# A change to a kernel

A Trainium2 kernel in raw Bass. Each change is traced through the code before it is run; then its result is given, and at the end why.

## The inputs

From the reference program:

~~~python
kernel_name = 'mk_adj_preln_d2_adj_r2_f0a128'
~~~

The reference program's inputs, by name, type and shape:

~~~text
x: float32 [3327, 256]
adj: float32 [3327, 3327]
L0_gnn_W1: float32 [256, 64]
L0_gnn_W2: float32 [64, 64]
L0_gnn_W3: float32 [256, 64]
L0_gnn_U1: float32 [2, 256, 256]
L0_gnn_U2: float32 [2, 256, 256]
L0_gnn_U3: float32 [2, 256, 256]
L0_gnn_gamma: float32 [256]
L0_gnn_beta: float32 [256]
L1_gnn_W_sa: float32 [256, 256]
L1_gnn_a_sa: float32 [1, 512]
L1_gnn_W_gcnb: float32 [256, 256]
L1_gnn_b_gcnb: float32 [256]
L1_gnn_Wa: float32 [1, 512]
L1_gnn_ba: float32 [1]
L1_gnn_Wb: float32 [1, 512]
L1_gnn_bb: float32 [1]
~~~

## The kernel

This version passes the check below.

~~~python
from contextlib import ExitStack
import numpy as np
import concourse.bass as bass
from concourse import mybir
F32 = mybir.dt.float32
U8 = mybir.dt.uint8
I8 = mybir.dt.int8
I32 = mybir.dt.int32
ALU = mybir.AluOpType
ACT = mybir.ActivationFunctionType
AX = mybir.AxisListType.X
P = 128
N = 3327
NT = -(-N // P)
NP = NT * P
D = 256
DA = 64
W = D + 2
WH = D + 4
HALF = NT // 2
LC = 512
NL = -(-N // LC)
AC = -(-NT // 4)
PAIRS = NT // 2
P_NUC = 0.9
LN_EPS = 1e-5
CLIP = 1e-12
SIG_MIN = -87.0
FLOOR = (1.0 - P_NUC) * 0.999 / N
SPAN = 1.01 / FLOOR
COARSE = (3, 5)
HALVINGS = (8, 11)
MORE_ROUNDS = (1, 3)
EXACT_STEPS = 42
EXACT_ROUNDS = 4
FILL = ((4,) * 7, (4,) * 8)
ROW_MAX_AT = 1
TAKE = ((1,) * 10, (1,) * 11)
SLACK = 4e-6
def chunk_base(step):
    return (NT, NT + 8 * NT, NT + 18 * NT)[step]
def build(nc, x, adj_t, w1t, w2, w3, u_all, wh, wg, rows, gate_bias, out):
    V = nc.vector
    with ExitStack() as ctx:
        def sb(name, shape, dt=F32):
            return ctx.enter_context(nc.sbuf_tensor(name, shape, dt))
        def ps(name, shape):
            return ctx.enter_context(nc.psum_tensor(name, shape, F32))
        def sem(name):
            return ctx.enter_context(nc.semaphore(name))
        xs = sb("xs", [P, NT * W])
        fb = sb("fb", [P, NT * 2 * D])
        xa = sb("xa", [P, NT * W])
        kq = [sb(f"kq{s}", [P, NP]) for s in range(2)]
        e_buf = [sb(f"e{i}", [P, NP]) for i in range(2)]
        a_buf = sb("a_buf", [P, NP])
        ring = sb("ring", [P, 2, HALF * P])
        tr = [sb(f"tr{i}", [P, 4 * P]) for i in range(2)]
        junk = sb("junk", [P, NP], U8)
        junk_act = sb("junk_act", [P, NP], I8)
        stage = sb("stage", [P, 6 * D])
        ident = sb("ident", [P, P])
        ones = sb("ones", [P, P])
        w_left = sb("w_left", [P, 2 * P])
        wqk = sb("wqk", [P, 2 * P])
        w1t_sb = sb("w1t_sb", [DA, D])
        w2_sb = sb("w2_sb", [DA, DA])
        q_st = [sb(f"q_st{i}", [DA, P]) for i in range(2)]
        neg_max = [sb(f"neg_max{i}", [P, 1]) for i in range(2)]
        z = [sb(f"z{i}", [P, 1]) for i in range(2)]
        inv_kept = [sb(f"inv_kept{i}", [P, 1]) for i in range(2)]
        inv_sum = sb("inv_sum", [P, 2])
        inv_sums = sb("inv_sums", [P, 2 * NT])
        col_sums = sb("col_sums", [P, NT])
        col_part = sb("col_part", [P, NT])
        tgt = sb("tgt", [P, 2])
        c_mid = [sb(f"c_mid{i}", [P, 1]) for i in range(2)]
        c_bias = sb("c_bias", [P, 1])
        c_off = sb("c_off", [P, 1])
        c_tgt = sb("c_tgt", [P, 1])
        c_relu = sb("c_relu", [P, 1])
        c_sign = sb("c_sign", [P, 1])
        c_sum = sb("c_sum", [P, 1])
        c_step = sb("c_step", [P, 1])
        lo = sb("lo", [P, 1])
        hi = sb("hi", [P, 1])
        mid = sb("mid", [P, 1])
        wid = sb("wid", [P, 1])
        inc = sb("inc", [P, 1])
        mass = sb("mass", [P, 1])
        above = sb("above", [P, 1])
        top8 = sb("top8", [P, 8])
        cum8 = sb("cum8", [P, 8])
        tau = sb("tau", [P, 1])
        kept = sb("kept", [P, 1])
        bad = sb("bad", [P, 2])
        flag = sb("flag", [P, 32])
        flag_t = sb("flag_t", [P, 32])
        flag_i = sb("flag_i", [P, 1], I32)
        bst = [sb(f"bst{i}", [P, 6]) for i in range(2)]
        mv = sb("mv", [P, 4])
        mvs = sb("mvs", [P, 2 * NT])
        std = sb("std", [P, NT])
        rstd = sb("rstd", [P, NT])
        shift = sb("shift", [P, NT])
        hb = sb("hb", [P, 3 * NT])
        n_w = sb("n_w", [P, 4])
        gate = sb("gate", [P, 4])
        den = sb("den", [P, 1])
        gb_sb = sb("gb_sb", [P, 2])
        x1 = fb[:, 0:NT * D]
        slb = fb[:, NT * D:NT * D + NP]
        hh = xa
        u_sb = kq[0][:, 0:6 * 2 * D]
        flat_ring = ring[:, :, :].rearrange("p a b -> p (a b)")
        wh_sb = flat_ring[:, 0:2 * WH]
        wg_sb = flat_ring[:, 2 * WH:2 * WH + 2 * W]
        rows_sb = flat_ring[:, 2 * WH + 2 * W:2 * WH + 2 * W + 5 * D]
        gamma, beta, a_left, a_right, b_gcn = (rows_sb[:, i * D:(i + 1) * D] for i in range(5))
        ts_st = stage[:, 0:D]
        work = stage[:, 2 * D:3 * D]
        work2 = stage[:, 3 * D:4 * D]
        out_st = [stage[:, 4 * D:5 * D], stage[:, 5 * D:6 * D]]
        bank_l = [ps(f"bank_l{i}", [P, LC]) for i in range(3)]
        bank_t = [ps(f"bank_t{i}", [P, LC]) for i in range(2)]
        bank_xa = ps("bank_xa", [P, LC])
        bank_s = ps("bank_s", [P, LC])
        bank_m = ps("bank_m", [P, LC])
        chunk_bank = [*bank_t, *bank_l, *bank_t, *bank_t[::-1], bank_t[1]]
        x_in = sem("x_in")
        w_in = sem("w_in")
        wqk_in = sem("wqk_in")
        u_in = sem("u_in")
        late_in = sem("late_in")
        const_ready = sem("const_ready")
        stats_ready = sem("stats_ready")
        std_ready = sem("std_ready")
        rstd_ready = sem("rstd_ready")
        h_ready = sem("h_ready")
        w12_done = sem("w12_done")
        w12_ready = sem("w12_ready")
        tr_done = sem("tr_done")
        tr_ready = sem("tr_ready")
        tr_used = sem("tr_used")
        kq_ready = sem("kq_ready")
        q_in = [sem(f"q_in{i}") for i in range(2)]
        l_done = sem("l_done")
        l_copied = sem("l_copied")
        max_ready = sem("max_ready")
        coarse_ready = sem("coarse_ready")
        a_ready = sem("a_ready")
        xa_ready = sem("xa_ready")
        adj_in = [sem(f"adj_in{i}") for i in range(2)]
        adj_used = sem("adj_used")
        adj_added = sem("adj_added")
        xb_ready = sem("xb_ready")
        inv_ready = sem("inv_ready")
        s_ready = sem("s_ready")
        y_ready = sem("y_ready")
        staged = sem("staged")
        w_left_ready = sem("w_left_ready")
        sl_ready = sem("sl_ready")
        hh_ready = sem("hh_ready")
        full_in = [sem(f"full_in{i}") for i in range(2)]
        score_ready = sem("score_ready")
        score_exp = sem("score_exp")
        et_ready = sem("et_ready")
        ts_done = sem("ts_done")
        ts_ready = sem("ts_ready")
        att_done = sem("att_done")
        gate_arg = sem("gate_arg")
        gate_exp = sem("gate_exp")
        comb_ready = sem("comb_ready")
        comb_exp = sem("comb_exp")
        out_ready = sem("out_ready")
        out_sent = [sem(f"out_sent{i}") for i in range(2)]
        block = ctx.enter_context(nc.Block())
        def steps(eng, iteration):
            iteration(0, 0, True, False, True)
            with eng.Fori(0, PAIRS - 1) as pr:
                iteration(2 * pr + 1, 1, True, True, True)
                iteration(2 * pr + 2, 0, True, True, True)
            iteration(NT - 1, 1, True, True, False)
            iteration(NT, 0, False, True, False)
        @block.sync
        def _(sp):
            for u in range(2):
                sp.sem_inc(out_sent[u], 16)
            for from_one in (kq_ready, xa_ready, a_ready, y_ready, hh_ready, sl_ready, ts_ready):
                sp.sem_inc(from_one, 1)
            sp.dma_start(x1, x).then_inc(x_in, 16)
            sp.dma_start(w1t_sb[:, :], w1t).then_inc(w_in, 16)
            sp.dma_start(w2_sb[:, :], w2).then_inc(w_in, 16)
            for c in range(2):
                sp.dma_start(wqk[:, c * P:c * P + DA], w3[c * P:(c + 1) * P, :]).then_inc(wqk_in, 16)
            def load_q(step, k, par):
                sp.dma_start(q_st[par][:, :], kq[step][DA:P, bass.ds(k * P, P)]).then_inc(q_in[par], 16)
            def load_adj(step, k):
                for half in range(2):
                    piece = 2 * (step * NT + k) + half
                    sp.wait_ge(adj_used, piece + 1)
                    if step == 0:
                        sp.wait_ge(adj_added, piece + 1)
                    sp.dma_start(ring[:, half, :], adj_t[bass.ds(2 * k + half, 1), :, :].rearrange(
                        "a p n -> (a p) n")).then_inc(adj_in[half], 16)
            for step in range(2):
                sp.wait_ge(kq_ready, 1 + (step + 1) * NT)
                load_q(step, 0, 0)
                load_q(step, 1, 1)
                if step == 1:
                    sp.wait_ge(adj_added, 2 * NT + 2)
                    sp.wait_ge(l_done, NL * NT)
                    sp.dma_start(u_sb, u_all).then_inc(u_in, 16)
                with sp.Fori(0, PAIRS - 1) as pr:
                    for u in range(2):
                        sp.wait_ge(l_done, NL * (step * NT + 2 * pr + u + 1))
                        load_q(step, 2 * pr + u + 2, u)
                        load_adj(step, 2 * pr + u)
                for u in range(2):
                    load_adj(step, NT - 2 + u)
            sp.wait_ge(adj_used, 4 * NT + 2)
            sp.wait_ge(y_ready, 1 + NT)
            sp.dma_start(wh_sb, wh).then_inc(late_in, 16)
            sp.dma_start(wg_sb, wg).then_inc(late_in, 16)
            sp.dma_start(rows_sb, rows).then_inc(late_in, 16)
            sp.dma_start(gb_sb[:, :], gate_bias).then_inc(late_in, 16)
            sp.dma_start(x1, x).then_inc(x_in, 16)
            def load_full(k, par):
                for half in range(2):
                    sp.dma_start(e_buf[par][:, half * HALF * P:(half + 1) * HALF * P],
                                 adj_t[bass.ds(2 * k + half, 1), :, :].rearrange("a p n -> (a p) n")
                                 ).then_inc(full_in[par], 16)
            def store(k, par):
                sp.wait_ge(out_ready, k + 1)
                sp.dma_start(out[bass.ds(k * P, P), :], out_st[par]).then_inc(out_sent[par], 16)
            sp.wait_ge(a_ready, 1 + 2 * NT)
            sp.wait_ge(tr_ready, chunk_base(2) + 2)
            load_full(0, 0)
            load_full(1, 1)
            with sp.Fori(0, PAIRS - 1) as pr:
                for u in range(2):
                    sp.wait_ge(et_ready, 2 * pr + u + 1)
                    sp.wait_ge(ts_done, 2 * pr + u + 1)
                    load_full(2 * pr + u + 2, u)
                    store(2 * pr + u, u)
            store(NT - 2, 0)
            sp.wait_ge(out_ready, NT)
            sp.dma_start(out[(NT - 1) * P:N, :], out_st[1][0:N - (NT - 1) * P, :]).then_inc(out_sent[1], 16)
            for u in range(2):
                sp.wait_ge(out_sent[u], 16 + 16 * PAIRS)
        @block.gpsimd
        def _(pool):
            nc.gpsimd.memset(ident[:, :], 0.0)
            nc.gpsimd.memset(ones[:, :], 1.0)
            nc.gpsimd.memset(flag[:, :], 0.0)
            nc.gpsimd.memset(col_sums[:, :], 1.0)
            for e in e_buf:
                nc.gpsimd.memset(e[:, N:NP], 0.0)
            for rows_with_ones in (xs, xa):
                cols = rows_with_ones[:, :].rearrange("p (k w) -> p k w", w=W)
                nc.gpsimd.memset(cols[:, :, D:W], 1.0)
            pool.drain()
            nc.gpsimd.affine_select(out=ident[:, :], in_=ident[:, :], compare_op=ALU.not_equal, fill=1.0,
                                    base=0, pattern=[[-1, P]], channel_multiplier=1)
            pool.drain().then_inc(const_ready, 1)
            pool.wait_ge(xb_ready, 1)
            pool.wait_ge(xa_ready, 1 + NT)
            with pool.Fori(0, NT) as k:
                pool.wait_ge(tr_done, chunk_base(1) + 10 * k)
                nc.gpsimd.tensor_copy(stage[:, 0:2 * D], fb[:, bass.ds(k * 2 * D, 2 * D)])
                nc.gpsimd.tensor_copy(stage[:, 4 * D:5 * D], xa[:, bass.ds(k * W, D)])
                pool.drain().then_inc(staged, 1)
        @block.tensor
        def _(pe):
            mm = nc.tensor.matmul
            pe.sem_inc(adj_used, 2)
            pe.sem_inc(tr_used, 2)
            pe.sem_inc(att_done, 2)
            pe.wait_ge(const_ready, 1)
            pe.wait_ge(w_in, 32)
            for c in range(2):
                last = mm(bank_m[:, c * DA:(c + 1) * DA], w1t_sb[:, c * P:(c + 1) * P], w2_sb[:, :],
                          start=True, stop=True)
            last.then_inc(w12_done, 1)
            pe.wait_ge(w12_ready, 1)
            pe.wait_ge(wqk_in, 32)
            def transpose_blocks(bank, blocks):
                for b, source in enumerate(blocks):
                    last = nc.tensor.transpose(bank[:, b * P:(b + 1) * P], source, ident[:, :])
                last.then_inc(tr_done, 1)
            def transpose_chunk(g, par, blocks):
                pe.wait_ge(tr_ready, g + 1)
                transpose_blocks(bank_t[par], blocks)
            def use_chunk(g, par, products):
                pe.wait_ge(tr_ready, g + 3)
                for o, b, other, start, stop in products:
                    last = mm(o, tr[par][:, b * P:(b + 1) * P], other, start=start, stop=stop)
                last.then_inc(tr_used, 1)
            def two_blocks(rows):
                return rows[:, 0:P], rows[:, P:2 * P]
            def project_kq(g, par, m):
                pe.wait_ge(tr_ready, g + 3)
                pe.wait_ge(kq_ready, 1 + m)
                for c in range(2):
                    last = mm(bank_m[:, 0:P], wqk[:, c * P:(c + 1) * P], tr[par][:, c * P:(c + 1) * P],
                              start=(c == 0), stop=(c == 1))
                last.then_inc(tr_used, 1)
            def first_kq(k, par, begins, ends, ahead):
                if begins:
                    pe.wait_ge(h_ready, k + 1)
                    transpose_chunk(k, par, two_blocks(stage[:, (4 + par) * D:(5 + par) * D]))
                if ends:
                    project_kq(k - 1, 1 - par, k - 1)
            steps(pe, first_kq)
            def logits(step, k, par):
                n = step * NT + k
                pe.wait_ge(q_in[par], 16 * (step * PAIRS + k // 2 + 1))
                for c in range(NL):
                    width = min(LC, N - c * LC)
                    pe.wait_ge(l_copied, NL * n + c - 2 if c >= 3 else NL * n)
                    mm(bank_l[c % 3][:, 0:width], q_st[par][:, :], kq[step][0:DA, c * LC:c * LC + width],
                       start=True, stop=True).then_inc(l_done, 1)
            def s_product(step, k):
                pe.wait_ge(s_ready, step * NT + k)
                src, row, width = (xs, W, D + 1) if step == 0 else (fb, 2 * D, 2 * D)
                mm(bank_s[:, 0:width], ident[:, :], src[:, bass.ds(k * row, width)], start=True, stop=False)
                yield
                for half in range(2):
                    pe.wait_ge(adj_in[half], 16 * (step * NT + k + 1))
                    for b in range(HALF):
                        j = half * HALF + b
                        last = mm(bank_s[:, 0:width], ring[:, half, b * P:(b + 1) * P],
                                  src[:, j * row:j * row + width], start=False, stop=(j == NT - 1))
                        if b == HALF - 1:
                            last.then_inc(adj_used, 1)
                        yield
            def some(work, n):
                for _ in range(n):
                    next(work, None)
            def a_product(step, k, between, n_between, logits_out):
                n = step * NT + k
                g = chunk_base(step) + (8 if step == 0 else 10) * k
                src = xs if step == 0 else xa
                pe.wait_ge(a_ready, 1 + n + 1)
                def product(c):
                    if c == 0:
                        pe.wait_ge(xa_ready, 1 + n)
                    use_chunk(g + c, c % 2, [(bank_xa[:, 0:D], j % 4, src[:, j * W:j * W + D],
                                              j == 0, j == NT - 1) for j in range(4 * c, min(4 * c + 4, NT))])
                def transpose_a(c):
                    transpose_blocks(chunk_bank[c], [a_buf[:, j * P:(j + 1) * P]
                                                     for j in range(4 * c, min(4 * c + 4, NT))])
                pe.wait_ge(tr_ready, g + 2)
                transpose_a(0)
                transpose_a(1)
                pe.wait_ge(l_copied, logits_out)
                for c in range(2, 5):
                    transpose_a(c)
                for c in range(AC):
                    if c < 2:
                        pe.wait_ge(tr_ready, g + c + 3)
                        transpose_a(5 + c)
                    product(c)
                    some(between, n_between[c])
                if step == 0:
                    pe.wait_ge(xa_ready, 1 + n + 1)
                    transpose_chunk(g + 7, 1, two_blocks(stage[:, 5 * D:6 * D]))
                    project_kq(g + 7, 1, NT + k)
                    return
                def four_blocks(c):
                    return [stage[:, (4 * c + b) * P:(4 * c + b + 1) * P] for b in range(4)]
                def z_product(c):
                    use_chunk(g + 7 + c, (7 + c) % 2,
                              [(bank_m[:, 0:D], b, u_sb[:, (4 * c + b) * D:(4 * c + b + 1) * D],
                                c == 0 and b == 0, c == 2 and b == 3) for b in range(4)])
                pe.wait_ge(staged, k + 1)
                pe.wait_ge(s_ready, n + 1)
                pe.wait_ge(u_in, 16)
                pe.wait_ge(kq_ready, 1 + 2 * NT)
                pe.wait_ge(y_ready, 1 + k)
                transpose_chunk(g + 7, 1, four_blocks(0))
                transpose_chunk(g + 8, 0, four_blocks(1))
                z_product(0)
                some(between, n_between[AC])
                pe.wait_ge(xa_ready, 1 + n + 1)
                transpose_chunk(g + 9, 1, four_blocks(2))
                z_product(1)
                z_product(2)
            for step in range(2):
                def iteration(k, par, begins, ends, ahead):
                    between = s_product(step, k) if begins else iter(())
                    if ahead:
                        logits(step, k + 1, 1 - par)
                    if ends:
                        a_product(step, k - 1, between, FILL[step],
                                  NL * (step * NT + (k + 2 if ahead else NT)))
                    for _ in between:
                        pass
                logits(step, 0, 0)
                if step == 1:
                    pe.wait_ge(xb_ready, 1)
                steps(pe, iteration)
            pe.wait_ge(late_in, 64)
            pe.wait_ge(w_left_ready, 1)
            def h_product(k, par, begins, ends, ahead):
                if begins:
                    pe.wait_ge(h_ready, NT + k + 1)
                    transpose_chunk(chunk_base(2) + k, par, two_blocks(stage[:, (4 + par) * D:(5 + par) * D]))
                if ends:
                    t = tr[1 - par]
                    pe.wait_ge(tr_ready, chunk_base(2) + k - 1 + 3)
                    pe.wait_ge(hh_ready, 1 + k - 1)
                    for c in range(2):
                        mm(bank_s[:, 0:WH], t[:, c * P:(c + 1) * P], wh_sb[:, c * WH:(c + 1) * WH],
                           start=(c == 0), stop=(c == 1))
                    for c in range(2):
                        last = mm(bank_m[:, 0:P], w_left[:, c * P:(c + 1) * P], t[:, c * P:(c + 1) * P],
                                  start=(c == 0), stop=(c == 1))
                    last.then_inc(tr_used, 1)
            steps(pe, h_product)
            def layer(k, par):
                g = chunk_base(2) + NT + k
                pe.wait_ge(full_in[par], 32 * (k // 2 + 1))
                pe.wait_ge(ts_ready, 1 + k)
                for j in range(NT):
                    last = mm(bank_xa[:, 0:D], e_buf[par][:, j * P:(j + 1) * P], xs[:, j * W:j * W + D],
                              start=(j == 0), stop=(j == NT - 1))
                last.then_inc(ts_done, 1)
                pe.wait_ge(et_ready, k + 1)
                pe.wait_ge(comb_ready, k + 1)
                for j in range(NT):
                    last = mm(bank_l[par][:, 0:D + 1], kq[par][:, j * P:(j + 1) * P], hh[:, j * W:j * W + D + 1],
                              start=(j == 0), stop=(j == NT - 1))
                last.then_inc(att_done, 1)
                pe.wait_ge(ts_ready, 1 + k + 1)
                transpose_chunk(g, par, two_blocks(ts_st))
                pe.wait_ge(comb_ready, k + 2)
                use_chunk(g, par, [(bank_l[2][:, 0:W], c, wg_sb[:, c * W:(c + 1) * W], c == 0, c == 1)
                                   for c in range(2)])
            pe.wait_ge(hh_ready, 1 + NT)
            with pe.Fori(0, PAIRS) as pr:
                for u in range(2):
                    layer(2 * pr + u, u)
        @block.scalar
        def _(act):
            def copy(dst, src, scale=1.0):
                return nc.scalar.activation(dst, src, ACT.Copy, scale=scale)
            act.sem_inc(tr_ready, 2)
            def copy_chunk(g, par, width, bank=None):
                act.wait_ge(tr_done, g + 1)
                act.wait_ge(tr_used, g + 1)
                copy(tr[par][:, 0:width], (bank or bank_t[par])[:, 0:width]).then_inc(tr_ready, 1)
            def root(count):
                act.wait_ge(stats_ready, count)
                nc.scalar.activation(std[:, :], std[:, :], ACT.Sqrt).then_inc(std_ready, 1)
                act.wait_ge(rstd_ready, count)
            def norm_relu(dst, k):
                return nc.scalar.activation(dst, x1[:, bass.ds(k * D, D)], ACT.Relu,
                                            bias=shift[:, bass.ds(k, 1)], scale=rstd[:, bass.ds(k, 1)])
            act.wait_ge(w12_done, 1)
            for c in range(2):
                last = copy(wqk[:, c * P + DA:(c + 1) * P], bank_m[:, c * DA:(c + 1) * DA])
            last.then_inc(w12_ready, 1)
            root(1)
            def first_kq(k, par, begins, ends, ahead):
                if begins:
                    act.wait_ge(tr_ready, k + 1)
                    norm_relu(stage[:, (4 + par) * D:(5 + par) * D], k).then_inc(h_ready, 1)
                if ends:
                    act.wait_ge(tr_used, k + 2)
                    copy(kq[0][:, bass.ds((k - 1) * P, P)], bank_m[:, 0:P]).then_inc(kq_ready, 1)
            steps(act, first_kq)
            def chunk_of(step, k):
                return chunk_base(step) + (8 if step == 0 else 10) * k
            def copy_logits(step, k, par):
                n = step * NT + k
                for c in range(NL):
                    width = min(LC, N - c * LC)
                    act.wait_ge(l_done, NL * n + c + 1)
                    if c == 0:
                        act.wait_ge(a_ready, n)
                    copy(e_buf[par][:, c * LC:c * LC + width], bank_l[c % 3][:, 0:width]).then_inc(l_copied, 1)
            def exps(step, k, par):
                act.drain()
                act.wait_ge(max_ready, step * NT + k + 1)
                nc.scalar.activation(e_buf[par][:, 0:N], e_buf[par][:, 0:N], ACT.Exp, bias=neg_max[par][:, :],
                                     accum_out=z[par][:, :])
                act.drain()
            def coarse_start(par):
                copy(c_tgt[:, :], z[par][:, :], -2.0 * P_NUC)
                copy(c_mid[par][:, :], z[par][:, :], FLOOR * SPAN ** 0.5)
            def coarse_sums(par):
                act.drain()
                copy(c_bias[:, :], c_mid[par][:, :], -2.0)
                nc.scalar.activation(c_off[:, :], c_mid[par][:, :], ACT.Identity, scale=float(N), bias=c_tgt[:, :])
                act.drain()
                nc.scalar.activation(junk_act[:, 0:N], e_buf[par][:, 0:N], ACT.Relu, scale=2.0, bias=c_bias[:, :],
                                     accum_out=c_relu[:, :])
            def coarse_count(par):
                act.drain()
                nc.scalar.activation(junk_act[:, 0:N], e_buf[par][:, 0:N], ACT.Sign, scale=2.0, bias=c_bias[:, :],
                                     accum_out=c_sign[:, :])
            def coarse_move(par, level, last):
                act.drain()
                nc.scalar.activation(c_sum[:, :], c_sign[:, :], ACT.Identity, scale=c_mid[par][:, :],
                                     bias=c_relu[:, :])
                act.drain()
                nc.scalar.activation(c_step[:, :], c_sum[:, :], ACT.Sign, bias=c_off[:, :])
                act.drain()
                nc.scalar.activation(c_step[:, :], c_step[:, :], ACT.Exp,
                                     scale=float(np.log(SPAN) * 0.5 ** (level + 2)))
                act.drain()
                moved = copy(c_mid[par][:, :], c_mid[par][:, :], c_step[:, :])
                if last:
                    moved.then_inc(coarse_ready, 1)
            def ahead_parts(step, k, par):
                parts = [lambda: (exps(step, k, par), coarse_start(par))]
                for level in range(COARSE[step]):
                    parts += [lambda: coarse_sums(par),
                              lambda level=level: (coarse_count(par),
                                                   coarse_move(par, level, level == COARSE[step] - 1))]
                return parts
            def out_of_s(step, k):
                act.wait_ge(inv_ready, step * NT + k + 1)
                act.wait_ge(adj_used, 2 * (step * NT + k) + 4)
                if step == 0:
                    copy(fb[:, bass.ds(k * 2 * D, D)], bank_s[:, 0:D], inv_sum[:, 0:1])
                    copy(fb[:, bass.ds(k * 2 * D + D, D)], bank_s[:, 0:D]).then_inc(s_ready, 1)
                else:
                    copy(stage[:, 2 * D:3 * D], bank_s[:, 0:D], inv_sum[:, 0:1])
                    copy(stage[:, 3 * D:4 * D], bank_s[:, D:2 * D], inv_sum[:, 1:2]).then_inc(s_ready, 1)
            def end_parts(step, k, par):
                g = chunk_of(step, k)
                def xa_out():
                    act.wait_ge(tr_used, g + AC + 2)
                    if step == 0:
                        copy(xa[:, bass.ds(k * W, D)], bank_xa[:, 0:D], inv_kept[par][:, :])
                    copy(stage[:, 5 * D:6 * D], bank_xa[:, 0:D], inv_kept[par][:, :]).then_inc(xa_ready, 1)
                def kq_out():
                    act.wait_ge(tr_used, g + 10)
                    copy(kq[1][:, bass.ds(k * P, P)], bank_m[:, 0:P]).then_inc(kq_ready, 1)
                parts = [lambda c=c: copy_chunk(g + c, c % 2, P * min(4, NT - 4 * c), chunk_bank[c])
                         for c in range(AC)]
                if step == 0:
                    return parts + [xa_out, lambda: copy_chunk(g + 7, 1, 2 * P), kq_out]
                return parts + [xa_out] + [lambda c=c: copy_chunk(g + c, c % 2, 4 * P) for c in (7, 8, 9)]
            for step in range(2):
                def iteration(k, par, begins, ends, ahead):
                    coarse = ahead_parts(step, k + 1, 1 - par) if ahead else []
                    ending = end_parts(step, k - 1, 1 - par) if ends else []
                    if ahead:
                        copy_logits(step, k + 1, 1 - par)
                    if ends:
                        out_of_s(step, k - 1)
                    for take in TAKE[step]:
                        for part in ending[:take]:
                            part()
                        ending = ending[take:]
                        for part in coarse[:1]:
                            part()
                        coarse = coarse[1:]
                    for part in ending + coarse:
                        part()
                copy_logits(step, 0, 0)
                exps(step, 0, 0)
                copy(c_mid[0][:, :], z[0][:, :], FLOOR * SPAN ** 0.5).then_inc(coarse_ready, 1)
                steps(act, iteration)
            root(2)
            root(3)
            def h_product(k, par, begins, ends, ahead):
                if begins:
                    act.wait_ge(tr_ready, chunk_base(2) + k + 1)
                    norm_relu(stage[:, (4 + par) * D:(5 + par) * D], k).then_inc(h_ready, 1)
                if ends:
                    act.wait_ge(tr_used, chunk_base(2) + k + 2)
                    copy(hh[:, bass.ds((k - 1) * W, D)], bank_s[:, 0:D])
                    copy(hb[:, bass.ds(3 * (k - 1), 3)], bank_s[:, D:D + 3])
                    copy(slb[:, bass.ds((k - 1) * P, P)], bank_m[:, 0:P]).then_inc(hh_ready, 1)
            steps(act, h_product)
            act.drain().then_inc(sl_ready, 1)
            def score_exps(k):
                act.wait_ge(score_ready, k + 1)
                nc.scalar.activation(a_buf[:, :], a_buf[:, :], ACT.Exp).then_inc(score_exp, 1)
            def layer(k, par, begins, ends, ahead):
                if ahead:
                    score_exps(k + 1)
                if ends:
                    copy_chunk(chunk_base(2) + NT + k - 1, 1 - par, 2 * P)
                    act.wait_ge(gate_arg, k)
                    nc.scalar.activation(gate[:, 2:4], gate[:, 0:2], ACT.Exp, scale=-1.0).then_inc(gate_exp, 1)
                    act.wait_ge(comb_ready, k + 2)
                    nc.scalar.activation(work2, work2, ACT.Exp, scale=-1.0).then_inc(comb_exp, 1)
                if begins:
                    act.wait_ge(ts_done, k + 1)
                    copy(ts_st, bank_xa[:, 0:D]).then_inc(ts_ready, 1)
            score_exps(0)
            steps(act, layer)
        @block.vector
        def _(dve):
            dve.sem_inc(comb_ready, 2)
            dve.sem_inc(adj_added, 2)
            dve.wait_ge(const_ready, 1)
            def pair_stats(src, pr):
                for u in range(2):
                    V.bn_stats(bst[u][:, :], src(2 * pr + u))
                dve.drain()
                for u in range(2):
                    V.bn_aggr(mv[:, 2 * u:2 * u + 2], bst[u][:, :])
                dve.drain()
                V.tensor_copy(mvs[:, bass.ds(4 * pr, 4)], mv[:, :])
            def copy_rows(first, h_first):
                with dve.Fori(0, PAIRS) as pr:
                    for u in range(2):
                        k = 2 * pr + u
                        dve.wait_ge(h_ready, h_first + k + 1)
                        V.tensor_copy(xs[:, bass.ds(k * W, D)], stage[:, (4 + u) * D:(5 + u) * D])
                        dve.wait_ge(tr_done, first + k + 1)
                        dve.wait_ge(tr_used, first + k + 1)
                        V.tensor_copy(tr[u][:, 0:2 * P], bank_t[u][:, 0:2 * P])
                        dve.drain().then_inc(tr_ready, 1)
            def norms(count):
                both = mvs[:, :].rearrange("p (k t) -> p k t", t=2)
                dve.drain()
                V.tensor_scalar(std[:, :], both[:, :, 1], LN_EPS, None, ALU.add).then_inc(stats_ready, 1)
                dve.wait_ge(std_ready, count)
                V.reciprocal(rstd[:, :], std[:, :])
                dve.drain()
                V.scalar_tensor_tensor(out=shift[:, :], in0=both[:, :, 0], scalar=-1.0, in1=rstd[:, :],
                                       op0=ALU.mult, op1=ALU.mult).then_inc(rstd_ready, 1)
            dve.wait_ge(x_in, 16)
            with dve.Fori(0, PAIRS) as pr:
                pair_stats(lambda k: x1[:, bass.ds(k * D, D)], pr)
            norms(1)
            copy_rows(0, 0)
            def mass_above(e, bound):
                V.scalar_tensor_tensor(out=junk[:, 0:N], in0=e[:, 0:N], scalar=bound, in1=e[:, 0:N],
                                       op0=ALU.is_ge, op1=ALU.mult, accum_out=mass[:, :])
                dve.drain()
            def targets(par):
                V.tensor_scalar(tgt[:, 0:1], z[par][:, :], P_NUC, None, ALU.mult)
                V.tensor_scalar(tgt[:, 1:2], z[par][:, :], P_NUC, 1.0 - SLACK, ALU.mult, ALU.mult)
                V.tensor_copy(mid[:, :], c_mid[par][:, :])
                dve.drain()
            def search(par, levels, last):
                for i in levels:
                    mass_above(e_buf[par], mid[:, :])
                    ratio = SPAN ** (0.5 ** (i + 1 if i == last else i + 2))
                    down = 1.0 if i == last else 1.0 / ratio
                    V.tensor_scalar(inc[:, :], mass[:, :], tgt[:, 0:1], ratio - down, ALU.is_ge, ALU.mult)
                    dve.drain()
                    V.scalar_tensor_tensor(out=hi[:, :] if i == last else mid[:, :], in0=inc[:, :], scalar=down,
                                           in1=mid[:, :], op0=ALU.add, op1=ALU.mult)
                    dve.drain()
            def threshold(par):
                e = e_buf[par]
                V.scalar_tensor_tensor(out=a_buf[:, :], in0=e[:, :], scalar=hi[:, :], in1=e[:, :],
                                       op0=ALU.is_lt, op1=ALU.mult, accum_out=mass[:, :])
                dve.drain()
                V.max(top8[:, :], a_buf[:, :])
                V.tensor_scalar(above[:, :], mass[:, :], -1.0, z[par][:, :], ALU.mult, ALU.add)
                dve.drain()
                V.tensor_tensor(above[:, :], above[:, :], tgt[:, 1:2], ALU.min)
                dve.drain()
                V.tensor_tensor_scan(cum8[:, :], top8[:, :], top8[:, :], above[:, :], ALU.add, ALU.max)
                dve.drain()
                V.tensor_tensor(cum8[:, :], cum8[:, :], top8[:, :], ALU.subtract)
                dve.drain()
                V.tensor_scalar(cum8[:, :], cum8[:, :], tgt[:, 0:1], 4.0, ALU.is_ge, ALU.mult)
                dve.drain()
                V.tensor_tensor(cum8[:, :], cum8[:, :], top8[:, :], ALU.add)
                dve.drain()
                V.tensor_reduce(tau[:, :], cum8[:, :], AX, ALU.min)
                dve.drain()
                V.scalar_tensor_tensor(out=a_buf[:, :], in0=e[:, :], scalar=tau[:, :], in1=e[:, :],
                                       op0=ALU.is_ge, op1=ALU.mult, accum_out=kept[:, :])
                dve.drain()
            def more_candidates(par, rounds):
                with dve.Fori(0, rounds):
                    V.tensor_scalar(bad[:, 0:1], kept[:, :], tgt[:, 1:2], None, ALU.is_lt)
                    V.tensor_tensor(inc[:, :], tau[:, :], hi[:, :], ALU.subtract)
                    dve.drain()
                    V.scalar_tensor_tensor(out=hi[:, :], in0=inc[:, :], scalar=bad[:, 0:1], in1=hi[:, :],
                                           op0=ALU.mult, op1=ALU.add)
                    dve.drain()
                    threshold(par)
            def search_exactly(par):
                e = e_buf[par]
                V.tensor_scalar(lo[:, :], z[par][:, :], FLOOR, None, ALU.mult)
                V.memset(wid[:, :], 1.01)
                dve.drain()
                with dve.Fori(0, EXACT_STEPS):
                    V.tensor_scalar(wid[:, :], wid[:, :], 0.5, None, ALU.mult)
                    dve.drain()
                    V.tensor_tensor(mid[:, :], lo[:, :], wid[:, :], ALU.add)
                    dve.drain()
                    mass_above(e, mid[:, :])
                    V.scalar_tensor_tensor(out=inc[:, :], in0=mass[:, :], scalar=tgt[:, 0:1], in1=wid[:, :],
                                           op0=ALU.is_ge, op1=ALU.mult)
                    dve.drain()
                    V.tensor_tensor(lo[:, :], lo[:, :], inc[:, :], ALU.add)
                    dve.drain()
                V.scalar_tensor_tensor(out=hi[:, :], in0=lo[:, :], scalar=1.0 + 2.0 ** -22, in1=wid[:, :],
                                       op0=ALU.mult, op1=ALU.add)
                dve.drain()
                threshold(par)
                more_candidates(par, EXACT_ROUNDS)
            def drop_ties(par):
                tie = e_buf[par]
                V.tensor_scalar(junk[:, :], a_buf[:, :], tau[:, :], None, ALU.is_equal)
                V.reciprocal(inc[:, :], tau[:, :])
                V.tensor_tensor(mid[:, :], tgt[:, 0:1], kept[:, :], ALU.subtract)
                V.tensor_scalar(lo[:, :], tau[:, :], -1.0, None, ALU.mult)
                dve.drain()
                V.tensor_tensor_scan(tie[:, :], junk[:, :], junk[:, :], 0.0, ALU.add, ALU.max)
                V.scalar_tensor_tensor(out=mid[:, :], in0=mid[:, :], scalar=inc[:, :], in1=ones[:, 0:1],
                                       op0=ALU.mult, op1=ALU.add)
                dve.drain()
                V.tensor_tensor(mid[:, :], mid[:, :], tie[:, NP - 1:NP], ALU.add)
                dve.drain()
                V.scalar_tensor_tensor(out=tie[:, :], in0=tie[:, :], scalar=mid[:, :], in1=junk[:, :],
                                       op0=ALU.is_ge, op1=ALU.mult)
                dve.drain()
                V.scalar_tensor_tensor(out=a_buf[:, :], in0=tie[:, :], scalar=lo[:, :], in1=a_buf[:, :],
                                       op0=ALU.mult, op1=ALU.add, accum_out=kept[:, :])
                dve.drain()
                V.memset(tie[:, N:NP], 0.0)
                dve.drain()
            def verdict():
                V.tensor_scalar(bad[:, 0:1], kept[:, :], tgt[:, 1:2], 100.0, ALU.is_lt, ALU.mult)
                V.tensor_scalar(bad[:, 1:2], kept[:, :], tau[:, :], tgt[:, 0:1], ALU.subtract, ALU.is_ge)
                dve.drain()
                V.tensor_tensor(flag[:, 0:1], bad[:, 0:1], bad[:, 1:2], ALU.add)
                dve.drain()
                V.transpose(flag_t[:, :], flag[:, :])
                dve.drain()
                V.tensor_reduce(flag_i[:, :], flag_t[:, :], AX, ALU.max)
                dve.drain()
                return last_verdict()
            def last_verdict():
                worst = [V.value_load(flag_i[32 * q:32 * q + 1, 0:1]) for q in range(4)]
                return worst[0] + worst[1] + worst[2] + worst[3]
            def mask(step, k, par):
                g = chunk_base(step) + (8 if step == 0 else 10) * k
                dve.wait_ge(tr_done, g - (1 if step == 0 else 3))
                threshold(par)
                first = verdict()
                with dve.If(first > 0):
                    with dve.If(first > 99):
                        more_candidates(par, MORE_ROUNDS[0])
                        second = verdict()
                        with dve.If(second > 99):
                            more_candidates(par, MORE_ROUNDS[1])
                            third = verdict()
                            with dve.If(third > 99):
                                search_exactly(par)
                                verdict()
                    final = last_verdict()
                    with dve.If(final > 0):
                        drop_ties(par)
                V.reciprocal(inv_kept[par][:, :], kept[:, :]).then_inc(a_ready, 1)
            def inverse_sums(step, k):
                dve.wait_ge(s_ready, step * NT + k)
                if step == 0:
                    dve.wait_ge(adj_used, 2 * k + 4)
                    V.tensor_scalar(inv_sum[:, 0:1], bank_s[:, D:D + 1], CLIP, None, ALU.max)
                    dve.drain()
                    V.reciprocal(inv_sum[:, 0:1], inv_sum[:, 0:1]).then_inc(inv_ready, 1)
                    dve.drain()
                    V.tensor_copy(inv_sums[:, bass.ds(2 * k, 1)], inv_sum[:, 0:1])
                else:
                    V.tensor_copy(inv_sum[:, :], inv_sums[:, bass.ds(2 * k, 2)]).then_inc(inv_ready, 1)
            def add_columns(k):
                for half in range(2):
                    part = col_part[:, half * HALF:(half + 1) * HALF]
                    dve.wait_ge(adj_in[half], 16 * (k + 1))
                    V.tensor_reduce(part, ring[:, half, :].rearrange("p (b n) -> p b n", n=P), AX,
                                    ALU.add).then_inc(adj_added, 1)
                dve.drain()
                V.tensor_tensor(col_sums[:, :], col_sums[:, :], col_part[:, :], ALU.add)
                dve.drain()
            def scale_xb():
                inv_col = inv_sums[:, :].rearrange("p (k t) -> p k t", t=2)[:, :, 1]
                V.tensor_scalar(col_sums[:, :], col_sums[:, :], CLIP, None, ALU.max)
                dve.drain()
                V.reciprocal(inv_col, col_sums[:, :])
                dve.drain()
                dve.wait_ge(s_ready, NT)
                xb = fb[:, :].rearrange("p (k t) -> p k t", t=2 * D)[:, :, D:2 * D]
                V.tensor_tensor(xb, xb, inv_col.unsqueeze(2).to_broadcast([P, NT, D]),
                                ALU.mult).then_inc(xb_ready, 1)
            def row_max(step, k, par):
                dve.wait_ge(l_copied, NL * (step * NT + k) + NL)
                V.tensor_reduce(neg_max[par][:, :], e_buf[par][:, 0:N], AX, ALU.max,
                                negate=True).then_inc(max_ready, 1)
            for step in range(2):
                def iteration(k, par, begins, ends, ahead):
                    if ends and not begins:
                        inverse_sums(step, k - 1)
                    if begins:
                        last = HALVINGS[step] - 1
                        first = COARSE[step] if ends else 0
                        dve.wait_ge(coarse_ready, step * NT + k + 1)
                        targets(par)
                        search(par, range(first, first + ROW_MAX_AT), last)
                        if ends:
                            inverse_sums(step, k - 1)
                        if ahead:
                            row_max(step, k + 1, 1 - par)
                        if step == 0:
                            add_columns(k)
                        search(par, range(first + ROW_MAX_AT, last + 1), last)
                        mask(step, k, par)
                    if ends and step == 1:
                        dve.wait_ge(tr_used, chunk_base(1) + 10 * (k - 1) + 12)
                        y = xs[:, bass.ds((k - 1) * W, D)]
                        V.tensor_tensor(y, bank_m[:, 0:D], y, ALU.add).then_inc(y_ready, 1)
                if step == 1:
                    scale_xb()
                row_max(step, 0, 0)
                steps(dve, iteration)
            dve.drain()
            with dve.Fori(0, PAIRS) as pr:
                pair_stats(lambda k: xs[:, bass.ds(k * W, D)], pr)
            norms(2)
            dve.wait_ge(x_in, 32)
            dve.wait_ge(late_in, 64)
            for c in range(2):
                w_sa = wh_sb[:, c * WH:c * WH + D]
                for i, (a, w) in enumerate(((a_left, work), (a_right, work2))):
                    dve.drain()
                    V.scalar_tensor_tensor(out=w, in0=w_sa, scalar=-1.0, in1=a, op0=ALU.mult, op1=ALU.mult,
                                           accum_out=n_w[:, 2 * c + i:2 * c + i + 1])
            dve.drain()
            for c in range(2):
                V.tensor_scalar(w_left[:, c * P:(c + 1) * P], ones[:, :], n_w[:, 2 * c:2 * c + 1], None, ALU.mult)
                V.tensor_copy(wh_sb[:, c * WH + D + 2:c * WH + D + 3], n_w[:, 2 * c + 1:2 * c + 2])
            dve.drain().then_inc(w_left_ready, 1)
            with dve.Fori(0, PAIRS) as pr:
                both = [(2 * pr + u, (work, work2)[u]) for u in range(2)]
                for k, w in both:
                    V.tensor_scalar(w, xs[:, bass.ds(k * W, D)], rstd[:, bass.ds(k, 1)],
                                    shift[:, bass.ds(k, 1)], ALU.mult, ALU.add)
                dve.drain()
                for k, w in both:
                    V.tensor_tensor(w, w, gamma, ALU.mult)
                dve.drain()
                for k, w in both:
                    V.tensor_tensor(w, w, beta, ALU.add)
                dve.drain()
                for k, w in both:
                    V.tensor_tensor(x1[:, bass.ds(k * D, D)], x1[:, bass.ds(k * D, D)], w, ALU.add)
                dve.drain()
                pair_stats(lambda k: x1[:, bass.ds(k * D, D)], pr)
            norms(3)
            copy_rows(chunk_base(2), NT)
            n_sr = hb[:, :].rearrange("p (k t) -> p k t", t=3)[:, :, 2]
            def scores(k):
                grid = a_buf[:, :].rearrange("p (j c) -> p j c", c=P)
                V.tensor_tensor(grid, slb[:, bass.ds(k * P, P)].unsqueeze(1).to_broadcast([P, NT, P]),
                                n_sr.unsqueeze(2).to_broadcast([P, NT, P]), ALU.add)
                dve.drain()
                V.scalar_tensor_tensor(out=a_buf[:, :], in0=a_buf[:, :], scalar=0.01, in1=a_buf[:, :],
                                       op0=ALU.mult, op1=ALU.min).then_inc(score_ready, 1)
            def masked(k, par):
                dve.wait_ge(score_exp, k + 1)
                dve.wait_ge(full_in[par], 32 * (k // 2 + 1))
                dve.wait_ge(att_done, k + 1)
                V.scalar_tensor_tensor(out=kq[par][:, :], in0=e_buf[par][:, :], scalar=0.0, in1=a_buf[:, :],
                                       op0=ALU.not_equal, op1=ALU.mult).then_inc(et_ready, 1)
            def combine(k, par):
                att, gcn = bank_l[par], bank_l[2]
                dve.wait_ge(att_done, k + 3)
                dve.wait_ge(tr_used, chunk_base(2) + NT + k + 3)
                V.tensor_tensor(gate[:, 0:2], gcn[:, D:W], hb[:, bass.ds(3 * k, 2)], ALU.add)
                V.tensor_scalar(den[:, :], att[:, D:D + 1], 1e-5, None, ALU.add)
                dve.drain()
                V.tensor_tensor(gate[:, 0:2], gate[:, 0:2], gb_sb[:, :], ALU.add)
                V.tensor_tensor(work, gcn[:, 0:D], b_gcn, ALU.add)
                V.reciprocal(den[:, :], den[:, :])
                dve.drain()
                V.tensor_scalar(gate[:, 0:2], gate[:, 0:2], SIG_MIN, None, ALU.max).then_inc(gate_arg, 1)
                dve.wait_ge(gate_exp, k + 1)
                V.tensor_scalar(gate[:, 2:4], gate[:, 2:4], 1.0, None, ALU.add)
                dve.drain()
                V.reciprocal(gate[:, 2:4], gate[:, 2:4])
                dve.drain()
                V.tensor_tensor(den[:, :], den[:, :], gate[:, 2:3], ALU.mult)
                V.tensor_scalar(work, work, gate[:, 3:4], None, ALU.mult)
                dve.drain()
                V.scalar_tensor_tensor(out=work2, in0=att[:, 0:D], scalar=den[:, :], in1=work, op0=ALU.mult,
                                       op1=ALU.add)
                dve.drain()
                V.tensor_scalar(work2, work2, SIG_MIN, None, ALU.max).then_inc(comb_ready, 1)
                dve.wait_ge(comb_exp, k + 1)
                V.tensor_scalar(work2, work2, 1.0, None, ALU.add)
                dve.drain()
                V.reciprocal(work2, work2)
                dve.drain()
                dve.wait_ge(out_sent[par], 16 + 16 * (k // 2))
                V.tensor_tensor(out_st[par], work2, x1[:, bass.ds(k * D, D)], ALU.add).then_inc(out_ready, 1)
            def layer(k, par, begins, ends, ahead):
                if begins:
                    masked(k, par)
                dve.drain()
                if ahead:
                    scores(k + 1)
                if ends:
                    combine(k - 1, 1 - par)
            dve.wait_ge(sl_ready, 2)
            scores(0)
            steps(dve, layer)
INPUTS = ("x", "adj_t", "w1t", "w2", "w3", "u_all", "wh", "wg", "rows", "gate_bias")
def kernel(**inputs):
    import concourse.bacc as bacc
    from concourse.bass_utils import run_bass_kernel_spmd
    a = {k: np.asarray(v) for k, v in inputs.items()}
    f32 = np.float32
    x = np.zeros((NP, D), f32)
    x[:N] = a["x"]
    adj = np.zeros((NP, NP), f32)
    adj[:N, :N] = a["adj"]
    blocks = adj.reshape(NT, P, NT, P)
    def halves(b):
        return np.ascontiguousarray(b.reshape(NT, P, 2, HALF * P).transpose(0, 2, 1, 3)).reshape(
            2 * NT, P, HALF * P)
    def by_feature(w):
        return np.ascontiguousarray(w.reshape(2, P, -1).transpose(1, 0, 2)).reshape(P, -1)
    u = [a["L0_gnn_U1"][0], a["L0_gnn_U2"][0], a["L0_gnn_U1"][1], a["L0_gnn_U2"][1],
         a["L0_gnn_U3"][0], a["L0_gnn_U3"][1]]
    wa, wb = a["L1_gnn_Wa"][0], a["L1_gnn_Wb"][0]
    rows = np.concatenate([a["L0_gnn_gamma"], a["L0_gnn_beta"], a["L1_gnn_a_sa"][0], a["L1_gnn_b_gcnb"]])
    gate_bias = np.concatenate([a["L1_gnn_ba"], a["L1_gnn_bb"]])
    arrays = {
        "x": np.ascontiguousarray(x.reshape(NT, P, D).transpose(1, 0, 2)).reshape(P, NT * D),
        "adj_t": halves(blocks.transpose(0, 3, 2, 1)),
        "w1t": np.ascontiguousarray(a["L0_gnn_W1"].T),
        "w2": a["L0_gnn_W2"],
        "w3": a["L0_gnn_W3"],
        "u_all": np.concatenate([by_feature(w) for w in u], axis=1),
        "wh": by_feature(np.concatenate([a["L1_gnn_W_sa"], wa[D:, None], wb[D:, None],
                                             np.zeros((D, WH - D - 2), f32)], axis=1)),
        "wg": by_feature(np.concatenate([a["L1_gnn_W_gcnb"], wa[:D, None], wb[:D, None]], axis=1)),
        "rows": np.ascontiguousarray(np.broadcast_to(rows, (P, rows.size))),
        "gate_bias": np.ascontiguousarray(np.broadcast_to(gate_bias, (P, 2))),
    }
    nc = bacc.Bacc("TRN2", target_bir_lowering=False, num_devices=1)
    args, fed = [], {}
    for name in INPUTS:
        fed[f"in_{name}"] = np.ascontiguousarray(arrays[name])
        args.append(nc.dram_tensor(f"in_{name}", arrays[name].shape, F32, kind="ExternalInput").ap())
    out = nc.dram_tensor("out", (N, D), F32, kind="ExternalOutput").ap()
    build(nc, *args, out)
    r = run_bass_kernel_spmd(nc, [fed], core_ids=[0])
    return r.results[0]["out"]
~~~

## The check

Each version is built for the chip and then run in the instruction-level simulator with its race detector on. The run must end, and the outputs must be finite and agree with the reference within bounds. A version can fail by a data race, a semaphore race, a deadlock, NaN or inf, wrong values, a read of memory that it has not written, or a refusal by the build. The simulator fills memory that was never written with NaN and refuses most reads of bytes that still belong to an earlier tile.

## Change 1, to the kernel above

~~~diff
--- before.py
+++ after.py
@@ -65,7 +65,7 @@
         wqk = sb("wqk", [P, 2 * P])
         w1t_sb = sb("w1t_sb", [DA, D])
         w2_sb = sb("w2_sb", [DA, DA])
-        q_st = [sb(f"q_st{i}", [DA, P]) for i in range(2)]
+        q_st = [sb(f"q_st{i}", [P, P]) for i in range(2)]
         neg_max = [sb(f"neg_max{i}", [P, 1]) for i in range(2)]
         z = [sb(f"z{i}", [P, 1]) for i in range(2)]
         inv_kept = [sb(f"inv_kept{i}", [P, 1]) for i in range(2)]
@@ -194,7 +194,7 @@
             for c in range(2):
                 sp.dma_start(wqk[:, c * P:c * P + DA], w3[c * P:(c + 1) * P, :]).then_inc(wqk_in, 16)
             def load_q(step, k, par):
-                sp.dma_start(q_st[par][:, :], kq[step][DA:P, bass.ds(k * P, P)]).then_inc(q_in[par], 16)
+                sp.dma_start(q_st[par][0:DA, :], kq[step][DA:P, bass.ds(k * P, P)]).then_inc(q_in[par], 16)
             def load_adj(step, k):
                 for half in range(2):
                     piece = 2 * (step * NT + k) + half
@@ -254,6 +254,8 @@
             nc.gpsimd.memset(ones[:, :], 1.0)
             nc.gpsimd.memset(flag[:, :], 0.0)
             nc.gpsimd.memset(col_sums[:, :], 1.0)
+            for q in q_st:
+                nc.gpsimd.memset(q[DA:P, :], 0.0)
             for e in e_buf:
                 nc.gpsimd.memset(e[:, N:NP], 0.0)
             for rows_with_ones in (xs, xa):
@@ -318,7 +320,7 @@
                 for c in range(NL):
                     width = min(LC, N - c * LC)
                     pe.wait_ge(l_copied, NL * n + c - 2 if c >= 3 else NL * n)
-                    mm(bank_l[c % 3][:, 0:width], q_st[par][:, :], kq[step][0:DA, c * LC:c * LC + width],
+                    mm(bank_l[c % 3][:, 0:width], q_st[par][:, :], kq[step][:, c * LC:c * LC + width],
                        start=True, stop=True).then_inc(l_done, 1)
             def s_product(step, k):
                 pe.wait_ge(s_ready, step * NT + k)
~~~

### Trace

1. Hunks in order.
- Hunk 1: `q_st[0..1]` grow from [64, 128] to [128, 128] fp32 in SBUF.
- Hunk 2: `load_q` writes `q_st[par][0:DA, :]` from `kq[step][DA:P, ...]`; semaphore `q_in[par]` unchanged.
- Hunk 3: two GpSimd memsets of `q[DA:P, :]` to 0.0, ahead of the drains and `const_ready`.
- Hunk 4: the logits matmul reads `kq[step][:, c*LC:c*LC+width]`, partitions 0..127; output `bank_l[c % 3]`, increment `l_done`.

2. Space. The row of each `q_st` stays 128 × 4 = 512 bytes, and a tensor with fewer partitions already reserves its bytes on all 128. The per-partition total does not move.

3. Shapes. N = 3327, NT = 26, NP = 3328, NL = 7, PAIRS = 13. The DMA moves [64, 128] to [64, 128]; the last load, k = 25, reads columns 3200..3327, inside NP. The matmul has stationary [128, 128] and moving [128, width], both starting at partition 0, contraction 128. Widths are 512 for c = 0..5 and 3327 − 3072 = 255 for c = 6. Output is 128 partitions × at most 512 fp32, one bank, `start=True, stop=True`. All operands are legal.

4. Memset legality and neighbours. GpSimd writes SBUF partitions 64..127, a quadrant start; no PSUM is touched. The Trainium skill, GPSIMD Engine Reference, warns that consecutive Pool instructions do not order the cores against each other. Does a neighbour share bytes? The neighbours write `col_sums` and `e[:, N:NP]`, and `affine_select` touches only `ident`. The tensors are disjoint, so the warning has nothing to act on.

5. Memset against the matmul read. Pool ends with `pool.drain().then_inc(const_ready, 1)`; TensorE begins with `pe.wait_ge(const_ready, 1)` before every matmul. The Trainium skill, PSUM — Partial Sum Buffer, gives an increment on a drain as a signal that the engine is idle. The zeros are therefore in place before `logits(0, 0, 0)`, and no later line rewrites partitions 64..127 of `q_st`.

6. Memset against the DMA. The memset covers partitions 64..127, the DMA 0..63: different bytes. The DMA is also downstream: `sp.wait_ge(kq_ready, 1 + NT)` needs ScalarE copies that wait on `tr_used` from matmuls after `const_ready`.

7. Reuse of `q_st[par][0:DA]`. In step 0, pr = 0, u = 0, `sp.wait_ge(l_done, 7)` precedes loading k = 2 into slot 0: all seven matmuls of n = 0 are complete. At pr = 11, u = 1 the wait is 7 × 24 = 168, covering n = 23, before k = 25 enters slot 1. TensorE waits `q_in[par]` ≥ 16, for k = 12 ≥ 112, for k = 25 ≥ 208, matching 13 loads per slot. The write footprint is the same as before.

8. New read of `kq[0][64:128]`. Who writes it? `copy(kq[0][:, bass.ds((k - 1) * P, P)], bank_m[:, 0:P]).then_inc(kq_ready, 1)` writes all 128 partitions for blocks 0..25, from a matmul with 128 output partitions. `kq_ready` starts at 1 and reaches 27; SP waits for 27, then `load_q(0, 0, 0)` increments `q_in[0]`, on which `logits` waits. Every byte is written and ordered before the first read. The concurrent `load_q` DMAs only read these rows.

9. New read of `kq[1][64:128]`. `kq_out` writes all partitions of block k and brings `kq_ready` to 53; `sp.wait_ge(kq_ready, 53)` precedes `load_q(1, 0, 0)`, and `logits(1, 0, 0)` waits `q_in[0]` ≥ 16 × 14 = 224. That chain covers all 26 blocks.

10. Overwrites. Could the `u_sb` DMA into `kq[0][:, 0:3072]` land under a logits read? `sp.wait_ge(l_done, NL * NT)` = 182 requires every step-0 logits matmul complete, and step 1 reads `kq[1]`. `masked` writes `kq[par]` after `dve.wait_ge(sl_ready, 2)`, which follows ScalarE's last `act.wait_ge(l_done, 364)` in `copy_logits` and its drain.

11. Values. Does zero meet NaN or inf? Rows 64..127 of `kq` are the product of `wqk` columns DA..P, copied from `bank_m` before `w12_ready`, with normalised or attention rows. These rows already feed the logits through `load_q`. Column 3327, the padding row, is not read by the moving operand since width ends at N. Finite times 0.0 adds 0.0, so each logit equals the 64-term sum, up to summation order.

12. Weighing. No semaphore count changes, so no new deadlock or semaphore race arises. The riskiest new access is the TensorE read of `q_st[par][64:128]` written by GpSimd, closed by `pe.wait_ge(const_ready, 1)`; next is `kq[step][64:128]`, closed by the `kq_ready` to `q_in` chain. The version is expected to pass.

Verdict before the run: it passes the check (chance of passing: 95 in 100).

### Result

The version failed with a data race.

~~~text
RaceCondition: Serialization hazard (Pool instruction with Q7 core 4 writing SBUF partitions 64-79 then Pool instruction with Q7 core 0 writing SBUF partitions 64-79): the earlier instruction is Pool instruction #8 and engine Pool is only synchronized with Pool instructions through #4 when the current instruction issues; two Q7 cores both reading, or both writing, the same 16 SBUF partitions at the same time can corrupt data and hang the Pool engine (seen on trn2 hardware). Make the Pool engine wait for the earlier instruction's completion before it issues the current one.
Earlier instruction:
I-350 :  PL Memset out=[dt.float32@col_sums_set:[[26, 128], [1, 26]]] mode=Const constant=1065353216 
Current instruction:
I-351 :  PL Memset out=[dt.float32@q_st0_set+8192:[[128, 64], [1, 128]]] mode=Const constant=0 
~~~

## Trying a fix

The message pairs two Pool writes to partitions 64-79. Earlier, I-350, instruction #8, is `nc.gpsimd.memset(col_sums[:, :], 1.0)`: it starts at partition 0, so core 4 writes them. Current, I-351, is the added `nc.gpsimd.memset(q[DA:P, :], 0.0)` on `q_st0`: cores count from its start partition 64, so core 0 writes them. Pool is synchronized only through #4, and no drain stands between. Disjoint bytes do not help, because the hazard goes by partitions. The same slip recurs at `q_st1`, and where the full-height `e_buf` memsets follow. A repair can put waits or explicit drains at both borders of the shifted memsets or align their cores with their neighbours. Starting both at partition 0 removes every shift with one line.

~~~diff
--- before.py
+++ after.py
@@ -256,5 +256,5 @@
             nc.gpsimd.memset(col_sums[:, :], 1.0)
             for q in q_st:
-                nc.gpsimd.memset(q[DA:P, :], 0.0)
+                nc.gpsimd.memset(q[:, :], 0.0)
             for e in e_buf:
                 nc.gpsimd.memset(e[:, N:NP], 0.0)
~~~

Every Pool operand now starts at partition 0, so each core keeps its own 16 partitions. The new risk is that the memsets also write rows 0..63, which `load_q` fills. Its first DMA waits for `kq_ready` at 27; those ScalarE copies need `tr_used` from matmuls after `const_ready`, which follows the Pool drains. The zeros are therefore complete before the DMA. Space and semaphore counts stay unchanged, so a hidden second fault is the smaller remaining risk. Chance of passing: 94 in 100.

The patched version passed the check.

The run confirms that whole-tile memsets of both `q_st` tensors pass the check; the patched version was not run on a chip. The patch cures the fault, with no added drain or wait. It gives up no part of the change: it only zeroes rows 0..63 as well, which `load_q` later overwrites. That makes the order in step 6 necessary, since the bytes are no longer different. The code shows no other shifted Pool operand to mend.

## Why change 1 failed

The deciding rule comes from the message: two Q7 cores must not both write, or both read, the same 16 partitions at once, even in different tensors. The cores are counted from the operand's start partition. The Trainium skill, GPSIMD Engine Reference, adds that consecutive Pool instructions do not order the cores.

Before the change, every Pool operand started at partition 0, so each group of 16 partitions always belonged to the same core. The hazard is real on trn2.

The trace in hindsight. Step 4 went wrong: "Does a neighbour share bytes?" and "The tensors are disjoint, so the warning has nothing to act on." It noted "partitions 64..127, a quadrant start" only as a matter of legality. It assumed without checking that disjoint bytes suffice, and it did not ask whether a start at partition 64 changes which core writes a partition.

The printed code showed the exposure. `q[DA:P, :]` is the only Pool operand that does not start at partition 0, and it sits between full-height memsets with no drain on either side. The step should have left this open as a risk.

Step 12 inherited the error by ranking TensorE's read of `q_st` as the riskiest access. Step 6 holds on its order: its chain through `const_ready` and `kq_ready` also covers the patched version, where its argument from different bytes no longer applies. The counts in steps 3 and 7 to 10 recount correctly (255, 168, 112, 208, 27, 53, 224, 182, 364).

To carry over. When a change adds a GpSimd compute instruction, compare the start partition of its operands with those of the GpSimd instructions around it. Where different starts make two cores both write, or both read, the same 16 partitions, check for a drain or completion wait between the two instructions. The tensors may be disjoint and the hazard is still there.
